# A change to a kernel

A Trainium2 kernel in raw Bass. Each change is traced through the code before it is run; then its result is given, and at the end why.

## The inputs

The reference program's inputs, by name, type and shape:

~~~text
x: float32 [8, 128, 512]
ctx_4096: float32 [8, 128, 512]
L0_attn_Wqkv: float32 [512, 384]
L0_attn_bqkv: float32 [384]
L0_attn_Wo: float32 [128, 512]
L0_attn_bo: float32 [512]
L0_ffn_W: float32 [512, 512]
L0_ffn_b: float32 [512]
L0_ffn_A: float32 [64, 512]
L0_ffn_B: float32 [512, 64]
L0_ffn_gate_w: float32 [4, 512]
L0_ffn_gate_b: float32 [4]
L1_attn_wq: float32 [512, 4096]
L1_attn_wk: float32 [512, 1024]
L1_attn_wv: float32 [512, 1024]
L1_attn_wo: float32 [4096, 512]
L1_xattn_Wq: float32 [512, 4096]
L1_xattn_bq: float32 [4096]
L1_xattn_Wkv: float32 [512, 2048]
L1_xattn_bkv: float32 [2048]
L1_xattn_Wo: float32 [4096, 512]
L1_xattn_bo: float32 [512]
L1_ffn_gate_w: float32 [8, 512]
L1_ffn_lora_A: float32 [8, 64, 512]
L1_ffn_lora_B: float32 [8, 512, 64]
~~~

## The kernel

This version passes the check below. Parts that the changes do not touch are left out, as marked.

~~~python
from contextlib import ExitStack
import concourse.bass as bass
from concourse import mybir
F32 = mybir.dt.float32
F32R = mybir.dt.float32r
U32 = mybir.dt.uint32
ALU = mybir.AluOpType
ACT = mybir.ActivationFunctionType
AX = mybir.AxisListType
P = 128
B = 8
D = 512
NC = D // P
TOK = B * P
HALF = TOK // 2
HB = B // 2
HD = 128
GROUPS = 8
REP = 4
TILES = 2 + REP
WT = TILES * D
WO = NC * D
NT, NO = WT // D, WO // D
RING = 5
K_TILE, V_TILE = 0, NT - 1
L0_K, L0_Q, L0_V, L0_RANKS, L0_OUT, L0_B = range(NT)
SLOT_ATTN, SLOT_XATTN, SLOT_MOE = 1, 1 + GROUPS, 1 + 2 * GROUPS
SLOTS = SLOT_MOE + 1
XH, XD = 8, 16
# ... lines 30 to 38 left out
def build(nc, x_in, ctx_in, w_tile, w_out, biases, consts, rows, out):
    with ExitStack() as stack:
        def sb(name, shape, dt=F32):
            return stack.enter_context(nc.sbuf_tensor(name, shape, dt))
        def sem(name):
            return stack.enter_context(nc.semaphore(name))
        x = sb("x", [P, B, D])
        xTh, xTl = sb("xTh", [P, NC, TOK], F32R), sb("xTl", [P, NC, TOK], F32R)
        cTh, cTl = sb("cTh", [P, NC, TOK], F32R), sb("cTl", [P, NC, TOK], F32R)
# ... lines 48 to 55 left out
        prob = sb("prob", [P, 2, D])
        sm = sb("sm", [P, 2, D])
        m1, m2 = sb("m1", [P, 2, D]), sb("m2", [P, 2, D])
        PTh, PTl = sb("PTh", [P, D], F32R), sb("PTl", [P, D], F32R)
        OTh, OTl = sb("OTh", [P, D], F32R), sb("OTl", [P, D], F32R)
        kvm = sb("kvm", [P, B, P + XH])
# ... lines 62 to 72 left out
        rden = sb("rden", [P, 2, NC, XH])
# ... lines 74 to 79 left out
        ps = stack.enter_context(nc.psum_tensor("ps", [P, 8, D], F32))
        pA = [ps[:, 0, :], ps[:, 1, :]]
        pS = [ps[:, 2, :], ps[:, 3, :]]
        pT = [ps[:, 4, :], ps[:, 5, :]]
        pO, pY = ps[:, 6, :], ps[:, 7, :]
        ident = cst[:, C_ID:C_ID + P]
        cosT = cst[:, C_COS:C_COS + P].unsqueeze(1).to_broadcast([P, HB, P])
        causal = cst[:, C_CAUSAL:C_CAUSAL + P].unsqueeze(1).to_broadcast([P, REP, P])
# ... lines 88 to 97 left out
        c_kv, c_rs, c_kvm = (sem("c_" + n) for n in ("kv", "rs", "kvm"))
# ... lines 99 to 108 left out
        def load_tile_chunk(sp, s, k):
            sp.dma_start(raw[:, (k + NO) % RING, :], w_tile[bass.ds(s, 1), k].rearrange("a p n -> p (a n)"))\
                .then_inc(raw_in[(k + NO) % RING], 16)
        def load_out_chunk(sp, s, k):
            sp.dma_start(raw[:, k, :], w_out[bass.ds(s, 1), k].rearrange("a p n -> p (a n)")).then_inc(raw_in[k], 16)
        def load_out_part(sp, s):
            for k in range(NO):
                sp.wait_ge(t_lo, s * NT + k + 2)
                load_out_chunk(sp, s, k)
        def load_next_tile_part(sp, s):
            for k in range(NT):
                if k == 0:
                    sp.wait_ge(t_lo, s * NT + NT)
                elif k < NT - 1:
                    sp.wait_ge(o_lo, s * NO + k)
# ... lines 124 to 126 left out
        def split_tile_hi(act, s, k, used=None):
            p = (k + NO) % RING
            act.wait_ge(raw_in[p], s * 32 + (32 if k == NT - 1 else 16))
            if used is not None:
                act.wait_ge(*used)
            act.activation(wth[:, k * D:(k + 1) * D], raw[:, p, :], ACT.Copy).then_inc(t_hi, 1)
        def split_tile_lo(pool, s, k):
            c = slice(k * D, (k + 1) * D)
            pool.wait_ge(t_hi, s * NT + k + 1)
            pool.tensor_tensor(wtl[:, c], raw[:, (k + NO) % RING, :], wth[:, c].bitcast(F32), ALU.subtract)\
                .then_inc(t_lo, 1)
        def split_out_hi(act, s, k):
            act.wait_ge(raw_in[k], s * 32 + 32)
            if k == 0 and not (isinstance(s, int) and s == 0):
                act.wait_ge(o_used, s)
            act.activation(woh[:, k * D:(k + 1) * D], raw[:, k, :], ACT.Copy).then_inc(o_hi, 1)
        def split_out_lo(eng, s, k):
            c = slice(k * D, (k + 1) * D)
            eng.wait_ge(o_hi, s * NO + k + 1)
            eng.tensor_tensor(wol[:, c], raw[:, k, :], woh[:, c].bitcast(F32), ALU.subtract).then_inc(o_lo, 1)
        def mm3(pe, o, wh, wl, xh, xl, first, last, before=None):
            mm = pe.matmul(o, wl, xh, start=first, stop=False)
            if before is not None:
                mm.then_inc(before, 1)
# ... lines 151 to 154 left out
        def tile_product(pe, o, t, half, src_h, src_l, before=None):
            cols = slice(half * HALF, (half + 1) * HALF)
            for c in range(NC):
                mm = mm3(pe, o, wt_tile(wth, c, t), wt_tile(wtl, c, t), src_h[:, c, cols], src_l[:, c, cols],
                         c == 0, c == NC - 1, before if c == 0 else None)
            return mm
        def turn_bank(k, b):
            return (pS if k in (attn.k, xattn.k) and b >= HB else pA)[b % 2]
        def turn_pe(pe, k, b):
# ... lines 164 to 169 left out
            for c in range(NC):
                t = pe.transpose(turn_bank(k, b)[:, c * P:(c + 1) * P], x[:, b, c * P:(c + 1) * P], ident)
            t.then_inc(xt_turned, 1)
        def turn_act(act, k, b):
            act.wait_ge(xt_turned, TURNS[k] + b + 1)
            act.activation(xTh[:, :, b * P:(b + 1) * P], four(turn_bank(k, b)), ACT.Copy).then_inc(xt_hi, 1)
# ... lines 176 to 184 left out
        def norm_stats(dve, k, b, summed=None):
# ... lines 186 to 190 left out
            if b % HB == HB - 1:
                h = slice(b - HB + 1, b + 1)
                dve.wait_ge(mv_ready, NORMS[k] + b + 1)
                if k < 2:
                    dve.tensor_scalar(shift[:, h], mv[:, h, 0], -1.0, None, ALU.mult)
                dve.tensor_scalar(vare[:, h], mv[:, h, 1], EPS, None, ALU.add).then_inc(var_ready, 1)
        def norm_pow(pool, k, half):
            h = slice(half * HB, (half + 1) * HB)
            pool.wait_ge(var_ready, HALVES[k] + half + 1)
            pool.tensor_tensor(rstd[:, h], vare[:, h], cst[:, C_POW:C_POW + HB], ALU.pow).then_inc(rstd_ready, 1)
        def norm_shift(pool, k, half):
            h = slice(half * HB, (half + 1) * HB)
            pool.wait_ge(rstd_ready, HALVES[k] + half + 1)
            pool.tensor_tensor(shift[:, h], shift[:, h], rstd[:, h], ALU.mult).then_inc(shift_ready, 1)
        def norm_apply_act(act, k, half):
            act.wait_ge(shift_ready, HALVES[k] + half + 1)
            for b in range(half * HB, (half + 1) * HB):
                act.activation(x[:, b, :], x[:, b, :], ACT.Identity, bias=shift[:, b:b + 1], scale=rstd[:, b:b + 1])\
                    .then_inc(normed, 1)
        def norm_apply(dve, k, half):
            dve.wait_ge(rstd_ready, HALVES[k] + half + 1)
            for b in range(half * HB, (half + 1) * HB):
                dve.tensor_scalar(x[:, b, :], x[:, b, :], mv[:, b, 0:1], rstd[:, b:b + 1], ALU.subtract, ALU.mult)\
                    .then_inc(normed, 1)
        class Softmax:
            def __init__(self, name):
                self.scores = sem(name + "_scores")
                self.masked = sem(name + "_masked") if name == "ga" else None
                self.max = sem(name + "_max")
                self.bias = sem(name + "_bias")
                self.exp = sem(name + "_exp")
                self.recip = sem(name + "_recip")
                self.prob = sem(name + "_prob")
        def soft_max(dve, sf, u, n, mask, s_free=None):
            dve.wait_ge(sf.scores, u + 1)
            src = four(pS[n])
            if mask:
                dve.tensor_tensor(four(sm[:, n, :]), src, causal, ALU.add).then_inc(sf.masked, 1)
                dve.wait_ge(sf.masked, u + 1)
                src = four(sm[:, n, :])
            dve.tensor_reduce(nmax[:, n, :], src, AX.X, ALU.max, negate=True).then_inc(sf.max, 1)
            dve.wait_ge(sf.max, u + 1)
            dve.tensor_scalar(nbias[:, n, :], nmax[:, n, :], SCALE, None, ALU.mult).then_inc(sf.bias, 1)
        def soft_exp(act, sf, u, n, mask):
            act.wait_ge(sf.bias, u + 1)
            for h in range(4):
                src = (sm[:, n, :] if mask else pS[n])[:, h * P:(h + 1) * P]
                a = act.activation(prob[:, n, h * P:(h + 1) * P], src, ACT.Exp, bias=nbias[:, n, h:h + 1],
                                   scale=SCALE, accum_out=esum[:, n, h:h + 1])
            a.then_inc(sf.exp, 1)
        def soft_recip(dve, sf, u, n):
            dve.wait_ge(sf.exp, u + 1)
            dve.reciprocal(rsum[:, n, :], esum[:, n, :]).then_inc(sf.recip, 1)
        def soft_norm(pool, sf, u, n):
            pool.wait_ge(sf.recip, u + 1)
            pool.tensor_tensor(four(prob[:, n, :]), four(prob[:, n, :]),
                               rsum[:, n, :].unsqueeze(2).to_broadcast([P, 4, P]), ALU.mult).then_inc(sf.prob, 1)
        l0 = Softmax("l0")
        a_ready, a_free = sem("l0_tile_ready"), sem("l0_tile_copied")
        l0_vturned, l0_vcopied = sem("l0_vturned"), sem("l0_vcopied")
        l0_pturned, l0_pcopied = sem("l0_pturned"), sem("l0_pcopied")
        l0_o, l0_ohi, l0_olo, l0_y = sem("l0_o"), sem("l0_ohi"), sem("l0_olo"), sem("l0_y")
        L0_TILES = [(t, half) for half in range(2) for t in (L0_K, L0_Q, L0_V)]
        def l0_bank(j):
            return pY if j < 3 else pA[j % 2]
        def l0_dst(t, half):
# ... lines 257 to 263 stand in the diff
        e_gate, e_gcopied, e_gturned = sem("e_gate"), sem("e_gcopied"), sem("e_gturned")
        e_up, e_diff, e_exp, e_hw = (sem("e_" + n) for n in ("up", "diff", "exp", "hw"))
        GATE_BANK = [pT[0], pA[0]]
        e_step = sem("e_step")
        e_scale = sem("e_scale")
        e_turned, e_hi, e_lo, e_y = (sem("e_" + n) for n in ("turned", "hi", "lo", "y"))
        def narrow_product(pe, bank, half, w0, n):
            xc = slice(half * HALF, (half + 1) * HALF)
            for c in range(NC):
                w = slice(w0 + c * P, w0 + c * P + n)
                mm = mm3(pe, bank[0:n, :], wth[:, w], wtl[:, w], xTh[:, c, xc], xTl[:, c, xc], c == 0, c == NC - 1)
            return mm
        def narrow_turn(pe, bank, half, n):
            for j in range(HB):
                t = pe.transpose(bank[:, j * P:j * P + n], prob[0:n, half, j * P:(j + 1) * P], ident[0:n, 0:n])
            return t
        def narrow_copy(act, bank, half, n):
            return act.activation(prob[0:n, half, :], bank[0:n, :], ACT.Copy)
        def cast4(ap, n):
            return ap.unsqueeze(2).to_broadcast([P, HB, n])
        def of_all(c, n):
            return cst[:, c:c + n].unsqueeze(1).to_broadcast([P, HB, n])
        def halves_of(bufs, half, rows=P):
            return bufs[2 * half][0:rows, :], bufs[2 * half + 1][0:rows, :]
        down_bufs = [PTh, PTl, OTh, OTl]
        def e_gates(pe, half):
            pe.wait_ge(xt_lo, TURNS[5] + (half + 1) * HB)
            if half == 0:
                pe.wait_ge(t_lo, SLOTS * NT)
            narrow_product(pe, GATE_BANK[half], half, NC * D, NE).then_inc(e_gate, 1)
        def e_gates_turn(pe, half):
            pe.wait_ge(e_gcopied, half + 1)
            narrow_turn(pe, GATE_BANK[half], half, NE).then_inc(e_gturned, 1)
        def e_gates_copy(act, half):
            act.wait_ge(e_gate, half + 1)
            narrow_copy(act, GATE_BANK[half], half, NE).then_inc(e_gcopied, 1)
        def e_hidden(pe, b):
            pe.wait_ge(xt_lo, TURNS[5] + b + 1)
            if b >= 2:
                pe.wait_ge(e_hw, b - 1)
            xc = slice(b * P, (b + 1) * P)
            for c in range(NC):
                w = slice(c * D, (c + 1) * D)
                mm = mm3(pe, pS[b % 2], xTh[:, c, xc], xTl[:, c, xc], wth[:, w], wtl[:, w], c == 0, c == NC - 1,
                         o_used if b == 1 and c == 0 else None)
            mm.then_inc(e_up, 1)
        def e_exps(act, half):
            act.wait_ge(e_diff, half + 1)
            act.activation(logit[:, :, :], logit[:, :, :], ACT.Exp).then_inc(e_exp, 1)
        def e_choose(dve, half):
            s0 = 14 * half
            lg = logit[:, :, :]
            bank = GATE_BANK[half].rearrange("p (j n) -> p j n", j=HB)[:, :, 0:NE]
            def first_best(n, src, one_hot, top, index):
# ... lines 318 to 321 left out
                dve.scalar_tensor_tensor(below[:, :, :], below[:, :, :], float(NE), of_all(C_IOTA, NE),
                                         ALU.mult, ALU.add).then_inc(e_step, 1)
# ... lines 324 to 334 left out
            dve.scalar_tensor_tensor(second[:, :, :], first[:, :, :], -4.0, lg, ALU.mult, ALU.add)\
# ... lines 336 to 341 left out
            dve.reciprocal(best[:, 5, :], best[:, 5, :]).then_inc(e_scale, 1)
            dve.tensor_tensor(lg, lg, first[:, :, :], ALU.mult).then_inc(e_scale, 1)
            dve.wait_ge(e_scale, 3 * half + 2)
            dve.tensor_tensor(weight[:, half, :, :], lg, cast4(best[:, 5, :], NE), ALU.mult).then_inc(e_scale, 1)
# ... lines 346 to 358 left out
        attn = Grouped("ga", SLOT_ATTN, 3, False)
# ... lines 360 to 395 left out
        def g_pe(pe, g, i, last, nxt):
# ... lines 397 to 417 left out
            def turn_p(b):
                pe.wait_ge(sf.prob, i * B + b + 1)
                turn(use(b), prob[:, b % 2, :])
            def scores(b):
# ... lines 422 to 425 left out
                for h in range(REP):
                    mm = pe.matmul(pS[b % 2][:, h * P:(h + 1) * P], qT[:, h, b * P:(b + 1) * P],
                                   KT[:, b * P:(b + 1) * P], start=True, stop=True)
                    if b == 0 and h == 0:
                        mm.then_inc(o_used, 1)
                mm.then_inc(sf.scores, 1)
# ... lines 432 to 435 left out
            def project(b):
                if b == 0:
                    pe.wait_ge(o_lo, i * NO + (g.slot + 1) * NO)
                pe.wait_ge(g.o_lo, i * B + b + 1)
                pe.wait_ge(g.y_added, i * B + b + 1)
                for h in range(REP):
                    c = slice(h * P, (h + 1) * P)
                    w = slice(h * D, (h + 1) * D)
                    mm = mm3(pe, pY, OTh[:, c], OTl[:, c], woh[:, w], wol[:, w], h == 0, h == REP - 1)
                mm.then_inc(g.y, 1)
# ... lines 446 to 454 left out
            for b in range(1, B):
# ... lines 456 to 465 left out
                elif not last:
# ... lines 467 to 479 left out
            elif g.cross:
# ... lines 481 to 486 left out
        def act_evacuate(act, g, t, half, bank, n, bias=None):
# ... lines 488 to 490 left out
            else:
                act.activation(tile_dst(t, half), bank, ACT.Copy).then_inc(g.vt, 1)
# ... lines 493 to 502 left out
        def g_act(act, g, i, last, nxt):
# ... lines 504 to 511 left out
            def split_high(n, o):
                act.wait_ge(g.turned, i * NU + n + 1)
                act.activation(o, four(pT[n % 2]), ACT.Copy).then_inc(g.t_hi, 1)
            def split_v(half):
                split_high(V1_USE if half else 0, Vh[:, half * HB:(half + 1) * HB, :])
            def exps(b):
# ... lines 518 to 521 left out
                for h in range(REP):
                    c = slice(h * P, (h + 1) * P)
                    src = pS[n][:, c] if g.cross else sm[:, n, c]
                    a = act.activation(prob[:, n, c], src, ACT.Exp, bias=nbias[:, n, h:h + 1],
                                       scale=SCALE, accum_out=esum[:, n, h:h + 1])
                a.then_inc(sf.exp, 1)
            def next_tile(k):
                split_tile_hi(act, i + (g.slot + 1), k, (g.tile_ready, i * TILES_OF + (NT + k + 1)))
            def out_chunks(ks):
                for k in ks:
                    split_out_hi(act, i + g.slot, k)
# ... lines 533 to 542 left out
            for b in range(B):
# ... lines 544 to 561 left out
                act.activation(OTh[:, :], pO, ACT.Copy).then_inc(g.o_hi, 1)
# ... lines 563 to 568 left out
        def dve_rope(dve, g, bank, ready, r, added_before):
# ... lines 570 to 573 left out
            dve.tensor_tensor(four(m1[:, n, :]), four(bank), cosT, ALU.mult)
            for a in range(2):
                s, d = slice((1 - a) * 64, (2 - a) * 64), slice(a * 64, a * 64 + 64)
                sn = cst[s, C_SIN:C_SIN + P].unsqueeze(1).to_broadcast([64, HB, P])
                op = dve.tensor_tensor(four(m2[d, n, :]), four(bank[s, :]), sn, ALU.mult)
# ... lines 579 to 583 left out
        def g_dve(dve, g, i, last, nxt):
# ... lines 585 to 608 left out
            def maxima(b):
# ... lines 610 to 618 left out
                dve.tensor_scalar(nbias[:, n, :], nmax[:, n, :], SCALE, None, ALU.mult).then_inc(sf.bias, 1)
            def recip(b):
                dve.wait_ge(sf.exp, i * B + b + 1)
                dve.reciprocal(rsum[:, b % 2, :], esum[:, b % 2, :]).then_inc(sf.recip, 1)
            def out_chunks(ks):
                for k in ks:
                    split_out_lo(dve, i + g.slot, k)
# ... lines 626 to 665 left out
        def pool_rope(pool, g, t, half, r, value):
            pool.wait_ge(g.rope_m, value)
            pool.tensor_tensor(tile_dst(t, half), m1[:, r % 2, :], m2[:, r % 2, :], ALU.add).then_inc(g.tile_done, 1)
# ... lines 669 to 672 left out
        def g_pool(pool, g, i, last, nxt):
# ... lines 674 to 678 left out
            def norm(b):
                n = b % 2
                pool.wait_ge(sf.recip, i * B + b + 1)
                pool.tensor_tensor(four(prob[:, n, :]), four(prob[:, n, :]),
                                   rsum[:, n, :].unsqueeze(2).to_broadcast([P, 4, P]), ALU.mult).then_inc(sf.prob, 1)
# ... lines 684 to 689 left out
            for b in range(1, B):
# ... lines 691 to 696 left out
                if last and b == HB:
                    norm_pow(pool, g.k, 0)
            if last:
                norm_pow(pool, g.k, 1)
# ... lines 701 to 729 left out
        def _(pe):
            pe.wait_ge(const_in, 16)
            def ctx_turn(b):
# ... lines 733 to 736 left out
                for c in range(NC):
                    cc = slice(c * P, (c + 1) * P)
                    pe.transpose(pT[b % 2][:, cc], prob[:, b % 2, cc], ident)
                    t = pe.transpose(pS[b % 2][:, cc], ctx_raw[:, b, cc], ident)
                t.then_inc(c_turned, 1)
            def ctx_kv(b):
# ... lines 743 to 746 left out
                for c in range(NC):
                    cc = slice(c * P, (c + 1) * P)
                    mm = pe.matmul(pO[:, 0:P], sm[:, b % 2, cc], m1[:, b % 2, cc], start=(c == 0), stop=(c == NC - 1))
                mm.then_inc(c_kv, 1)
# ... lines 751 to 757 left out
            def l0_scores(half):
# ... lines 759 to 761 left out
                for j in range(HB):
                    b = half * HB + j
                    mm = pe.matmul(pS[half][:, j * P:(j + 1) * P], qT[:, 0, b * P:(b + 1) * P],
                                   KT[:, b * P:(b + 1) * P], start=True, stop=True)
                mm.then_inc(l0.scores, 1)
# ... lines 767 to 769 left out
                    t = pe.transpose(pT[half][:, j * P:(j + 1) * P], VT[:, half, j * P:(j + 1) * P], ident)
                t.then_inc(l0_vturned, 1)
            def l0_pturn(half):
                pe.wait_ge(l0.prob, half + 1)
                pe.wait_ge(l0_vcopied, half + 1)
                for j in range(HB):
                    t = pe.transpose(pT[half][:, j * P:(j + 1) * P], prob[:, half, j * P:(j + 1) * P], ident)
                t.then_inc(l0_pturned, 1)
            def l0_values(half):
                pe.wait_ge(l0_pcopied, half + 1)
                if half:
                    pe.wait_ge(l0_olo, half)
                for j in range(HB):
                    c = slice(j * P, (j + 1) * P)
                    mm = pe.matmul(pO[:, c], m1[:, half, c], sm[:, half, c], start=True, stop=True)
                mm.then_inc(l0_o, 1)
            def l0_project(half, j):
                b = half * HB + j
                c, w = slice(j * P, (j + 1) * P), slice(L0_OUT * D, (L0_OUT + 1) * D)
                pe.wait_ge(l0_olo, half + 1)
                if b == 0:
                    pe.wait_ge(t_lo, L0_OUT + 1)
                    pe.wait_ge(a_free, 2 * 3)
                if b >= 2:
                    pe.wait_ge(added, ADDS[0] + b - 1)
                mm3(pe, pA[b % 2], OTh[:, c], OTl[:, c], wth[:, w], wtl[:, w], True, True).then_inc(l0_y, 1)
            for b in range(B):
                turn_pe(pe, 0, b)
                ctx_turn(b)
                if b:
                    ctx_kv(b - 1)
                if b >= 5:
                    l0_tile(b - 5)
            ctx_kv(B - 1)
            l0_tile(3)
            l0_scores(0)
            l0_vturn(0)
            l0_tile(4)
            l0_pturn(0)
            l0_tile(5)
            l0_values(0)
            l0_scores(1)
            l0_vturn(1)
            l0_project(0, 0)
            l0_project(0, 1)
            l0_project(0, 2)
            l0_pturn(1)
            l0_project(0, 3)
            l0_values(1)
            for j in range(HB):
                l0_project(1, j)
# ... lines 821 to 846 stand in the diff
            UP = [pS[0], pS[1], pO, pY]
            pe.wait_ge(t_lo, NT)
            pe.wait_ge(o_lo, NO)
            def f_ranks(half):
                pe.wait_ge(xt_lo, TURNS[2] + (half + 1) * HB)
                narrow_product(pe, pT[half], half, L0_RANKS * D, LR + NE0).then_inc(f_ah, 1)
            def f_ranks_turn(half):
                pe.wait_ge(f_acopied, half + 1)
                narrow_turn(pe, pT[half], half, LR + NE0).then_inc(f_aturned, 1)
            def f_up(b):
                pe.wait_ge(xt_lo, TURNS[2] + b + 1)
                if b >= 4:
                    pe.wait_ge(added, ADDS[2] + b - 3)
                xc = slice(b * P, (b + 1) * P)
                for c in range(NC):
                    w = slice(c * D, (c + 1) * D)
                    mm3(pe, UP[b % 4], xTh[:, c, xc], xTl[:, c, xc], woh[:, w], wol[:, w], c == 0, False)
            def f_turn(half):
                pe.wait_ge(f_hm, half + 1)
                for j in range(HB):
                    t = pe.transpose(pT[half][0:LR, j * P:(j + 1) * P], m1[:, half, j * LR:(j + 1) * LR], ident)
                t.then_inc(f_turned, 1)
            def f_down(b):
                pe.wait_ge(f_lo, b // HB + 1)
                c, w = slice((b % HB) * P, (b % HB + 1) * P), slice(L0_B * D, (L0_B + 1) * D)
                th, tl = halves_of(down_bufs, b // HB, LR)
                mm3(pe, UP[b % 4], th[:, c], tl[:, c], wth[0:LR, w], wtl[0:LR, w], False, True).then_inc(f_y, 1)
            f_ranks(0)
            f_up(0)
            f_ranks_turn(0)
            f_up(1)
            for b in range(HB, B):
                turn_pe(pe, 2, b)
            for b in range(B):
                if b % HB == 0:
                    f_turn(b // HB)
                if b < B - 2:
                    f_up(b + 2)
                if b == 0:
                    f_ranks(1)
                if b == 1:
                    f_ranks_turn(1)
                if b >= B - 2:
                    for c in (0, 1) if b == B - 2 else (2, 3):
                        turn_pe(pe, attn.k, c)
                f_down(b)
            pe_rest(pe, attn, range(NT))
            grouped(pe, g_pe, attn, (xattn.k, xattn))
            grouped(pe, g_pe, xattn, (5, None))
            def e_turn(b):
# ... lines 897 to 899 left out
                for c in range(NC):
                    t = pe.transpose(pT[b % 2][:, c * P:(c + 1) * P], m1[:, b % 2, c * P:(c + 1) * P], ident)
                t.then_inc(e_turned, 1)
            def e_down(b):
# ... lines 904 to 907 left out
                for c in range(NC):
                    cc, w = slice(c * P, (c + 1) * P), slice(c * D, (c + 1) * D)
                    mm = mm3(pe, ps[:, 6 + b % 2, :], th[:, cc], tl[:, cc], woh[:, w], wol[:, w], c == 0, c == NC - 1)
                mm.then_inc(e_y, 1)
# ... lines 912 to 920 left out
            for b in range(B):
# ... lines 922 to 929 left out
                if b == 0:
                    pe.wait_ge(o_lo, SLOTS * NO)
                e_down(b)
        @block.scalar
        def _(act):
            def ctx_exp(b):
                act.wait_ge(c_max, b + 1)
                if b >= 2:
                    act.wait_ge(c_turned, b - 1)
                act.activation(prob[:, b % 2, :], ctx_raw[:, b, :], ACT.Exp, bias=cmax[:, b:b + 1],
                               accum_out=csum[:, b:b + 1]).then_inc(c_exp, 1)
            def l0_evacuate(j):
                t, half = L0_TILES[j]
                act.wait_ge(a_ready, j + 1)
                act.activation(l0_dst(t, half), l0_bank(j), ACT.Identity, bias=tbias[:, t:t + 1]).then_inc(a_free, 1)
            def l0_vcopy(half):
                act.wait_ge(l0_vturned, half + 1)
                act.activation(m1[:, half, :], pT[half], ACT.Copy).then_inc(l0_vcopied, 1)
            def l0_pcopy(half):
                act.wait_ge(l0_pturned, half + 1)
                act.activation(sm[:, half, :], pT[half], ACT.Copy).then_inc(l0_pcopied, 1)
            def l0_out(half):
                act.wait_ge(l0_o, half + 1)
                if half:
                    act.wait_ge(l0_y, HB)
                act.activation(OTh[:, :], pO, ACT.Copy).then_inc(l0_ohi, 1)
            ctx_exp(0)
            for b in range(B):
                turn_act(act, 0, b)
                if b < B - 1:
                    ctx_exp(b + 1)
                act.wait_ge(c_turned, b + 1)
                act.activation(cTh[:, :, b * P:(b + 1) * P], four(pS[b % 2]), ACT.Copy).then_inc(c_act, 1)
                if b >= 2:
                    act.wait_ge(c_kv, b - 1)
                act.activation(sm[:, b % 2, :], pT[b % 2], ACT.Copy).then_inc(c_keys, 1)
                if b < NT - 1:
                    split_tile_hi(act, 0, b)
                if b == 5:
                    act.wait_ge(bias_in, 16)
                if b >= 5:
                    l0_evacuate(b - 5)
            l0_evacuate(3)
            soft_exp(act, l0, 0, 0, False)
            l0_vcopy(0)
            l0_evacuate(4)
            l0_pcopy(0)
            l0_evacuate(5)
            l0_out(0)
            soft_exp(act, l0, 1, 1, False)
            l0_vcopy(1)
            split_tile_hi(act, 0, NT - 1)
            split_out_hi(act, 0, 0)
            l0_pcopy(1)
# ... lines 984 to 1002 stand in the diff
            for b in range(HB):
                turn_act(act, 2, b)
            norm_apply_act(act, 1, 1)
            f_ranks_copy(0)
            for b in range(HB, B):
                turn_act(act, 2, b)
            def f_split(half):
                act.wait_ge(f_turned, half + 1)
                act.activation(halves_of(down_bufs, half, LR)[0], pT[half][0:LR, :], ACT.Copy).then_inc(f_hi, 1)
            f_split(0)
            f_ranks_copy(1)
            for k in range(L0_RANKS, NT - 1):
                split_tile_hi(act, SLOT_ATTN, k, (f_ah, 2))
            f_split(1)
            act.wait_ge(res_ready, BIASES[2] + B)
            act.dma_start(row[:, 0:D], rows[R_BO5:R_BO5 + D].partition_broadcast(P)).then_inc(row_in, 16)
            for b in range(HB):
                turn_act(act, attn.k, b)
            split_tile_hi(act, SLOT_ATTN, NT - 1, (f_y, B))
            act_rest(act, attn, range(NT))
            grouped(act, g_act, attn, (xattn.k, xattn))
            grouped(act, g_act, xattn, (5, None))
            for k in range(NO):
                split_out_hi(act, SLOT_MOE, k)
            turn_act(act, 5, 4)
            turn_act(act, 5, 5)
            for b in range(B):
                if b == 1:
                    turn_act(act, 5, 6)
                    turn_act(act, 5, 7)
                act.wait_ge(e_turned, b + 1)
                act.activation(halves_of(down_bufs, b % 2)[0], pT[b % 2], ACT.Copy).then_inc(e_hi, 1)
                if b == 1:
                    e_gates_copy(act, 1)
                if b == 2:
                    e_exps(act, 1)
        @block.vector
        def _(dve):
            dve.wait_ge(const_in, 16)
            for b in range(B):
                op = dve.tensor_copy(kvm[:, b, P:P + XH], cst[:, C_GROUP:C_GROUP + XH])
            op.then_inc(c_set, 1)
            def ctx_max(b):
                dve.wait_ge(ctx_loaded[b], 16)
                dve.tensor_reduce(cmax[:, b:b + 1], ctx_raw[:, b, :], AX.X, ALU.max, negate=True).then_inc(c_max, 1)
            def ctx_kvm(b):
                dve.wait_ge(c_exp, b + 1)
                dve.reciprocal(crs[:, b:b + 1], csum[:, b:b + 1]).then_inc(c_rs, 1)
                dve.wait_ge(c_rs, b + 1)
                dve.wait_ge(c_kv, b + 1)
                dve.scalar_tensor_tensor(kvm[:, b, 0:P], pO[:, 0:P], crs[:, b:b + 1], cst[:, C_BLOCK:C_BLOCK + P],
                                         ALU.mult, ALU.mult).then_inc(c_kvm, 1)
            def l0_out_low(half):
                dve.wait_ge(l0_ohi, half + 1)
                dve.tensor_tensor(OTl[:, :], pO, OTh[:, :].bitcast(F32), ALU.subtract).then_inc(l0_olo, 1)
            def l0_add(b):
                dve.wait_ge(l0_y, b + 1)
                dve.wait_ge(res_ready, BIASES[0] + b + 1)
                dve.tensor_tensor(x[:, b, :], pA[b % 2], x[:, b, :], ALU.add).then_inc(added, 1)
                norm_stats(dve, 0, b)
            ctx_max(0)
            ctx_max(1)
            for b in range(B):
                if b < B - 2:
                    ctx_max(b + 2)
                turn_dve(dve, 0, b)
                dve.wait_ge(c_act, b + 1)
                dve.tensor_tensor(cTl[:, :, b * P:(b + 1) * P], four(pS[b % 2]),
                                  cTh[:, :, b * P:(b + 1) * P].bitcast(F32), ALU.subtract).then_inc(c_low, 1)
                if b:
                    ctx_kvm(b - 1)
            ctx_kvm(B - 1)
            soft_max(dve, l0, 0, 0, False)
            soft_recip(dve, l0, 0, 0)
            l0_out_low(0)
            soft_max(dve, l0, 1, 1, False)
            l0_add(0)
            soft_recip(dve, l0, 1, 1)
            for b in range(1, HB):
                l0_add(b)
# ... lines 1083 to 1106 stand in the diff
                dve.wait_ge(x2_turned, b + 1)
                dve.tensor_tensor(x[:, b, :], ps[:, 6 + b % 2, :], x[:, b, :], ALU.add).then_inc(added, 1)
                norm_stats(dve, 1, b)
            dve.wait_ge(row_in, 32)
            def f_choose(half):
                s0 = 6 * half
                four_seqs = pT[half].rearrange("p (j n) -> p j n", j=HB)
                lg, bl = logit[:, :, 0:NE0], below[:, :, 0:NE0]
                top, index = best[:, 0, :], best[:, 1, :]
                dve.wait_ge(f_aturned, half + 1)
                dve.tensor_tensor(lg, four_seqs[:, :, LR:LR + NE0],
                                  row[:, D:D + NE0].unsqueeze(1).to_broadcast([P, HB, NE0]), ALU.add)\
                    .then_inc(f_step, 1)
                dve.wait_ge(f_step, s0 + 1)
                dve.tensor_reduce(top, lg, AX.X, ALU.max).then_inc(f_step, 1)
                dve.wait_ge(f_step, s0 + 2)
                dve.tensor_tensor(bl, lg, cast4(top, NE0), ALU.is_lt).then_inc(f_step, 1)
                dve.wait_ge(f_step, s0 + 3)
                dve.scalar_tensor_tensor(bl, bl, float(NE), of_all(C_IOTA, NE0), ALU.mult, ALU.add).then_inc(f_step, 1)
                dve.wait_ge(f_step, s0 + 4)
                dve.tensor_reduce(index, bl, AX.X, ALU.min).then_inc(f_step, 1)
                dve.wait_ge(f_step, s0 + 5)
                dve.tensor_tensor(keep[:, :, :], of_all(C_SEG, LR), cast4(index, LR), ALU.is_le).then_inc(f_step, 1)
                dve.wait_ge(f_step, s0 + 6)
                dve.tensor_tensor(m1[:, half, 0:HB * LR].rearrange("p (j r) -> p j r", j=HB), keep[:, :, :],
                                  four_seqs[:, :, 0:LR], ALU.mult).then_inc(f_hm, 1)
            f_choose(0)
            for b in range(HB, B):
                turn_dve(dve, 2, b)
            for b in range(B):
                if b % HB == 0:
                    dve.wait_ge(f_hi, b // HB + 1)
                    th, tl = halves_of(down_bufs, b // HB, LR)
                    dve.tensor_tensor(tl, pT[b // HB][0:LR, :], th.bitcast(F32), ALU.subtract).then_inc(f_lo, 1)
                if b == 1:
                    f_choose(1)
                if b >= B - 2:
                    for c in (0, 1) if b == B - 2 else (2, 3):
                        turn_dve(dve, attn.k, c)
                dve.wait_ge(f_y, b + 1)
                dve.wait_ge(res_ready, BIASES[2] + b + 1)
                dve.tensor_tensor(x[:, b, :], [pS[0], pS[1], pO, pY][b % 4], x[:, b, :], ALU.add).then_inc(added, 1)
                norm_stats(dve, 2, b)
                if b == 4:
                    norm_apply(dve, 2, 0)
            dve_first(dve, attn, range(2))
            norm_apply(dve, 2, 1)
            for k in range(2, NT):
                dve_first(dve, attn, [k])
                for b in TURNS_AFTER.get(k, ()):
                    turn_dve(dve, attn.k, b)
# ... lines 1158 to 1161 left out
            def e_weigh(b):
# ... lines 1163 to 1165 left out
                if b >= 2:
                    dve.wait_ge(e_turned, b - 1)
                dve.tensor_tensor(m1[:, b % 2, :].rearrange("p (e r) -> p e r", e=NE),
                                  pS[b % 2].rearrange("p (e r) -> p e r", e=NE),
                                  weight[:, b // HB, b % HB, :].unsqueeze(2).to_broadcast([P, NE, D // NE]),
                                  ALU.mult).then_inc(e_hw, 1)
            def e_split(b):
                dve.wait_ge(e_hi, b + 1)
                th, tl = halves_of(down_bufs, b % 2)
                dve.tensor_tensor(tl, pT[b % 2], th.bitcast(F32), ALU.subtract).then_inc(e_lo, 1)
            norm_apply(dve, xattn.k, 1)
            e_weigh(0)
            turn_dve(dve, 5, 4)
            turn_dve(dve, 5, 5)
            e_split(0)
            turn_dve(dve, 5, 6)
            turn_dve(dve, 5, 7)
            e_weigh(1)
            for b in range(B):
                if b < B - 2:
                    e_weigh(b + 2)
                if b < B - 1:
                    e_split(b + 1)
                dve.wait_ge(e_y, b + 1)
                dve.tensor_tensor(x[:, b, :], ps[:, 6 + b % 2, :], x[:, b, :], ALU.add).then_inc(added, 1)
                norm_stats(dve, 5, b)
                if b == 1:
                    e_choose(dve, 1)
                if b == B - 2:
                    norm_apply(dve, 5, 0)
            norm_apply(dve, 5, 1)
        @block.gpsimd
        def _(pool):
            pool.wait_ge(const_in, 16)
            for b in range(B):
                bc = slice(b * P, (b + 1) * P)
                pool.wait_ge(c_low, b + 1)
                if b >= 2:
                    pool.wait_ge(c_kv, b - 1)
                pool.tensor_tensor(four(m1[:, b % 2, :]), cTh[:, :, bc].bitcast(F32), cTl[:, :, bc].bitcast(F32), ALU.add)\
                    .then_inc(c_copied, 1)
                if b < NT - 1:
                    split_tile_lo(pool, 0, b)
            for b in range(HB):
                residual_bias(pool, 0, b, 2)
            soft_norm(pool, l0, 0, 0)
            for b in range(HB, B):
                residual_bias(pool, 0, b, 2)
            soft_norm(pool, l0, 1, 1)
            split_tile_lo(pool, 0, NT - 1)
# ... lines 1216 to 1229 stand in the diff
                residual_bias(pool, 2, b, 3)
            for k in range(L0_RANKS, NT - 1):
                split_tile_lo(pool, SLOT_ATTN, k)
            norm_pow(pool, 2, 0)
            norm_pow(pool, 2, 1)
            split_tile_lo(pool, SLOT_ATTN, NT - 1)
            pool_first(pool, attn, range(NT))
            grouped(pool, g_pool, attn, (xattn.k, xattn))
            for b in range(B):
                residual_bias(pool, xattn.k, b, 4)
            grouped(pool, g_pool, xattn, (5, None))
            for k in range(NO):
                split_out_lo(pool, SLOT_MOE, k)
            norm_pow(pool, 5, 0)
            norm_pow(pool, 5, 1)
def constants():
    import numpy as np
    c = np.zeros((P, CONSTS), np.float32)
    c[:, C_ID:C_ID + P] = np.eye(P)
    inv = 1.0 / 500000.0 ** (np.arange(0, HD, 2, dtype=np.float64) / HD)
    wavelen = 2.0 * np.pi / inv
    smooth = (1024 / wavelen - 1.0) / (4.0 - 1.0)
    scaled = np.where(wavelen > 1024 / 1.0, inv / 8.0, inv)
    mid = (wavelen <= 1024 / 1.0) & (wavelen >= 1024 / 4.0)
    scaled = np.where(mid, (1 - smooth) * inv / 8.0 + smooth * inv, scaled).astype(np.float32)
    emb = np.arange(P, dtype=np.float32)[:, None] * scaled[None, :]
    cos, sin = np.cos(emb).T, np.sin(emb).T
    c[:, C_COS:C_COS + P] = np.concatenate([cos, cos])
    c[:, C_SIN:C_SIN + P] = np.concatenate([sin, -sin])
    c[:, C_CAUSAL:C_CAUSAL + P] = np.where(np.tril(np.ones((P, P))) > 0, 0.0, NEG)
    head = np.arange(P) // XD
    c[:, C_BLOCK:C_BLOCK + P] = head[:, None] == head[None, :]
    c[:, C_GROUP:C_GROUP + XH] = head[:, None] == np.arange(XH)[None, :]
    c[:, C_SEG:C_SEG + LR] = np.searchsorted([8, 16, 32, 64], np.arange(LR), side="right")
    c[:, C_IOTA:C_IOTA + NE] = np.arange(NE)
    c[:, C_POW:C_POW + 8] = -0.5
    return c
def chunks(w):
    return w.reshape(-1, P, w.shape[1]).transpose(1, 0, 2)
def layout(a):
    import numpy as np
    wt = np.zeros((SLOTS, NT, P, D), np.float32)
    wo = np.zeros((SLOTS, NO, P, D), np.float32)
    bias = np.zeros((P, SLOTS, 8), np.float32)
    def tile(s, t, w):
        wt[s, t] = chunks(w).reshape(P, D)
    def columns(w, n):
        return w[:, n * P:(n + 1) * P]
    for t, n in ((L0_K, 1), (L0_V, 2), (L0_Q, 0)):
        tile(0, t, columns(a["L0_attn_Wqkv"], n))
        bias[:, 0, t] = a["L0_attn_bqkv"][n * P:(n + 1) * P]
    wt[0, L0_OUT] = a["L0_attn_Wo"]
    ranks = wt[0, L0_RANKS].reshape(P, NC, P)
# ... lines 1283 to 1285 left out
    wo[0] = a["L0_ffn_W"].T.reshape(NO, P, D)
    for g in range(GROUPS):
        s = SLOT_ATTN + g
# ... lines 1289 to 1292 left out
        wo[s] = a["L1_attn_wo"][g * D:(g + 1) * D].reshape(NO, P, D)
# ... lines 1294 to 1301 left out
        wo[s] = a["L1_xattn_Wo"][g * D:(g + 1) * D].reshape(NO, P, D)
    s = SLOT_MOE
    wt[s, :NC] = a["L1_ffn_lora_A"].reshape(D, D).T.reshape(NC, P, D)
    wt[s, NC].reshape(P, NC, P)[:, :, :NE] = chunks(a["L1_ffn_gate_w"].T)
    wo[s] = a["L1_ffn_lora_B"].transpose(0, 2, 1).reshape(NO, P, D)
# ... lines 1307 to 1324 left out
~~~

## The check

Each version is built for the chip and then run in the instruction-level simulator with its race detector on. The run must end, and the outputs must be finite and agree with the reference within bounds. A version can fail by a data race, a semaphore race, a deadlock, NaN or inf, wrong values, a read of memory that it has not written, or a refusal by the build. The simulator fills memory that was never written with NaN and refuses most reads of bytes that still belong to an earlier tile.

## Change 1, to the kernel above

~~~diff
--- before.py
+++ after.py
@@ -257,7 +257,12 @@
             c = slice(half * HALF, (half + 1) * HALF)
             return {L0_K: KT[:, c], L0_V: VT[:, half, :], L0_Q: qT[:, 0, c]}[t]
         x2_exp, x2_num, x2_rden = sem("x2_exp"), sem("x2_num"), sem("x2_rden")
-        x2_mul, x2_turned = sem("x2_mul"), sem("x2_turned")
+        x2_copied, x2_mul, x2_turned = sem("x2_copied"), sem("x2_mul"), sem("x2_turned")
+        def x2_banks(b):
+            pair = 2 + 2 * (b % 2)
+            return ps[:, pair:pair + 2, 0:2 * (P + XH)].rearrange("p k (c w) -> p k c w", c=2)
+        def by_chunk(buf, b):
+            return buf[:, b % 2].rearrange("p (k c) w -> p k c w", k=2)
         f_ah, f_acopied, f_aturned, f_hm = (sem("f_" + n) for n in ("ah", "acopied", "aturned", "hm"))
         f_step = sem("f_step")
         f_turned, f_hi, f_lo, f_y = (sem("f_" + n) for n in ("turned", "hi", "lo", "y"))
@@ -821,26 +826,27 @@
             def x2_product(b):
                 pe.wait_ge(x2_exp, b + 1)
                 if b >= 2:
-                    pe.wait_ge(x2_mul, 2 * (b - 1))
-                pair = 2 + 2 * (b % 2)
+                    pe.wait_ge(x2_copied, b - 1)
+                    pe.wait_ge(x2_rden, b - 1)
                 for c in range(NC):
-                    o = ps[:, pair + c // 2, (c % 2) * (P + XH):(c % 2 + 1) * (P + XH)]
-                    mm = pe.matmul(o, prob[:, b % 2, c * P:(c + 1) * P], kvm[:, b, :], start=True, stop=True)
+                    mm = pe.matmul(x2_banks(b)[:, c // 2, c % 2, :], prob[:, b % 2, c * P:(c + 1) * P], kvm[:, b, :], start=True, stop=True)
                 mm.then_inc(x2_num, 1)
             def x2_turn(b):
-                pe.wait_ge(x2_mul, 2 * (b + 1))
+                pe.wait_ge(x2_mul, b + 1)
                 if b >= 2:
                     pe.wait_ge(added, ADDS[1] + b - 1)
                 for c in range(NC):
                     t = pe.transpose(ps[:, 6 + b % 2, c * P:(c + 1) * P], m2[:, b % 2, c * P:(c + 1) * P], ident)
                 t.then_inc(x2_turned, 1)
-            for b in range(B):
-                x2_product(b)
-                if b == B - 1:
+            x2_product(0)
+            x2_product(1)
+            for b in range(B - 1):
+                if b < B - 2:
+                    x2_product(b + 2)
+                if b == B - 2:
                     turn_pe(pe, 2, 0)
                     turn_pe(pe, 2, 1)
-                if b:
-                    x2_turn(b - 1)
+                x2_turn(b)
             turn_pe(pe, 2, 2)
             turn_pe(pe, 2, 3)
             x2_turn(B - 1)
@@ -984,19 +990,30 @@
             l0_out(1)
             act.wait_ge(res_ready, BIASES[0] + B)
             act.dma_start(row[:, 0:D], rows[R_B1:R_B1 + D].partition_broadcast(P)).then_inc(row_in, 16)
-            norm_apply_act(act, 0, 0)
-            for b in range(B):
-                if b == HB:
-                    norm_apply_act(act, 0, 1)
+            def x2_exps(b):
                 act.wait_ge(normed, NORMS[0] + b + 1)
                 if b >= 2:
                     act.wait_ge(x2_num, b - 1)
                 act.activation(prob[:, b % 2, :], x[:, b, :], ACT.Exp).then_inc(x2_exp, 1)
-                if 1 <= b < NO:
-                    split_out_hi(act, 0, b)
-                elif HB <= b < HB + L0_RANKS:
-                    split_tile_hi(act, SLOT_ATTN, b - HB, (l0_y, B))
-            norm_apply_act(act, 1, 0)
+            norm_apply_act(act, 0, 0)
+            x2_exps(0)
+            x2_exps(1)
+            for b in range(B):
+                if b == 2:
+                    norm_apply_act(act, 0, 1)
+                if b < B - 2:
+                    x2_exps(b + 2)
+                act.wait_ge(x2_num, b + 1)
+                if b >= 2:
+                    act.wait_ge(x2_mul, b - 1)
+                act.activation(m1[:, b % 2, :].rearrange("p (k c w) -> p k c w", k=2, c=2), x2_banks(b)[:, :, :, 0:P],
+                               ACT.Copy).then_inc(x2_copied, 1)
+                if b < NO - 1:
+                    split_out_hi(act, 0, b + 1)
+                elif b < NO - 1 + L0_RANKS:
+                    split_tile_hi(act, SLOT_ATTN, b - (NO - 1), (l0_y, B))
+                if b == 6:
+                    norm_apply_act(act, 1, 0)
             def f_ranks_copy(half):
                 act.wait_ge(f_ah, half + 1)
                 narrow_copy(act, pT[half], half, LR + NE0).then_inc(f_acopied, 1)
@@ -1083,24 +1100,16 @@
             l0_out_low(1)
             for b in range(HB, B):
                 l0_add(b)
-            def x2_divide(b):
-                pair = 2 + 2 * (b % 2)
+            def x2_recip(b):
                 dve.wait_ge(x2_num, b + 1)
-                both = ps[:, pair:pair + 2, 0:2 * (P + XH)].rearrange("p k (c w) -> p k c w", c=2)
-                dve.reciprocal(rden[:, b % 2, :, :].rearrange("p (k c) g -> p k c g", k=2), both[:, :, :, P:P + XH])\
-                    .then_inc(x2_rden, 1)
-                dve.wait_ge(x2_rden, b + 1)
-                if b >= 2:
-                    dve.wait_ge(x2_turned, b - 1)
-                for k in range(2):
-                    o = m2[:, b % 2, 2 * k * P:2 * (k + 1) * P].rearrange("p (c g e) -> p c g e", c=2, g=XH)
-                    i0 = both[:, k, :, 0:P].rearrange("p c (g e) -> p c g e", g=XH)
-                    r = rden[:, b % 2, 2 * k:2 * k + 2, :].unsqueeze(3).to_broadcast([P, 2, XH, XD])
-                    dve.tensor_tensor(o, i0, r, ALU.mult).then_inc(x2_mul, 1)
-            x2_divide(0)
-            for b in range(B):
-                if b < B - 1:
-                    x2_divide(b + 1)
+                if b >= 2:
+                    dve.wait_ge(x2_mul, b - 1)
+                dve.reciprocal(by_chunk(rden, b), x2_banks(b)[:, :, :, P:P + XH]).then_inc(x2_rden, 1)
+            x2_recip(0)
+            x2_recip(1)
+            for b in range(B):
+                if b < B - 2:
+                    x2_recip(b + 2)
                 if b >= B - 2:
                     for c in (0, 1) if b == B - 2 else (2, 3):
                         turn_dve(dve, 2, c)
@@ -1216,14 +1225,26 @@
             split_out_lo(pool, 0, 0)
             norm_pow(pool, 0, 0)
             norm_shift(pool, 0, 0)
-            for k in range(1, NO):
-                split_out_lo(pool, 0, k)
+            def x2_weigh(b):
+                pool.wait_ge(x2_copied, b + 1)
+                pool.wait_ge(x2_rden, b + 1)
+                if b >= 2:
+                    pool.wait_ge(x2_turned, b - 1)
+                pool.tensor_tensor(m2[:, b % 2, :].rearrange("p (g e) -> p g e", e=XD),
+                                   m1[:, b % 2, :].rearrange("p (g e) -> p g e", e=XD),
+                                   rden[:, b % 2].rearrange("p c g -> p (c g)").unsqueeze(2).to_broadcast([P, NC * XH, XD]),
+                                   ALU.mult).then_inc(x2_mul, 1)
             norm_pow(pool, 0, 1)
             norm_shift(pool, 0, 1)
+            for b in range(B):
+                x2_weigh(b)
+                if b < NO - 1:
+                    split_out_lo(pool, 0, b + 1)
+                if b == HB:
+                    norm_pow(pool, 1, 0)
+                    norm_shift(pool, 1, 0)
             for k in range(L0_RANKS):
                 split_tile_lo(pool, SLOT_ATTN, k)
-            norm_pow(pool, 1, 0)
-            norm_shift(pool, 1, 0)
             norm_pow(pool, 1, 1)
             norm_shift(pool, 1, 1)
             for b in range(B):
~~~

### Trace

1. Hunks in order.
- Setup adds semaphore `x2_copied`, view `x2_banks(b)` (banks 2,3 for even b, 4,5 for odd b, columns 0:272) and `by_chunk`.
- PE: `x2_product` now waits on `x2_copied` and `x2_rden`. `x2_turn` waits on `x2_mul` at b+1. Products run two ahead.
- ACT: `x2_exps` runs two ahead, and a new copy takes PSUM into `m1[:, b % 2, :]`. `split_out_hi`, `split_tile_hi` and two of the `norm_apply_act` calls move.
- DVE: `x2_divide` becomes `x2_recip`, which only writes `rden`.
- Pool: `x2_weigh` multiplies `m1` by `rden` into `m2`. `norm_pow`, `norm_shift` and `split_out_lo` move.

2. Shapes. P+XH = 136, so 2*136 = 272 splits as c=2, w=136, inside a 512-column bank. `x2_banks(b)[:, c // 2, c % 2, :]` gives the same bank and columns as the removed `o`. Each matmul has `start=True, stop=True`, so clearing the bank's bits harms no accumulation. The ACT operands are both [128,2,2,128]. In `rden`, the `(c g)` index is c*8+g over 32 groups of 16, and m1 column c*128+g*16+e matches it. Pool touches only SBUF (m1, rden, m2), so the rule that GpSimd cannot reach PSUM holds.

3. Are m1, m2 and rden overwritten too early?
- Copy b=0 waits `x2_num` 1. PE issues `l0_values(1)`, the last reader of the old m1, before `x2_product(0)`, and the Trainium skill (TensorE) has matmuls complete in program order.
- Copy b=2 waits `x2_mul` 1, so weigh(0) has read slot 0. Copy 7 waits 6, meaning weigh(5).
- `x2_recip(2)` also waits `x2_mul` 1 before rewriting rden slot 0.
- weigh(2) waits `x2_turned` 1, so the m2 slot 0 transpose is done.
- weigh(b) waits both `x2_copied` and `x2_rden` at b+1, so its inputs are written.
- `f_choose` later writes m1 on DVE after `x2_turned` 8, which follows `x2_mul` 8.

4. prob and the product banks. `x2_exps(2)` waits `x2_num` 1, so product 0 has read prob slot 0. `x2_product(2)` rewrites banks 2,3 after `x2_copied` 1 and `x2_rden` 1, so both readers of pair 0 are done. Product 7 waits 6 and 6, covering pair 5. Before product 0, the l0 readers of banks 2 to 5 precede `x2_exps(0)` through the `l0` chain and `l0_pcopy(1)`. After product 7, `f_ranks(0)` and `f_up` follow `xt_lo` for turn 3, which comes after copy 7 on ACT and recip 7 on DVE.

5. Does the reordered schedule deadlock? First trips: ACT issues exps 0 and 1, then at b=0 exps 2 (x2_num 1), copy 0 and `split_out_hi(0, 1)`. PE has product 0, product 1, product 2, turn 0. DVE has recip 0, 1, 2, with recip 2 needing `x2_mul` 1 from weigh(0). Pool reaches weigh(0) after `norm_pow(pool, 0, 1)`, which needs `var_ready` from DVE's `l0_add(7)`. That precedes `x2_recip(0)`, so nothing cycles.

6. Middle trip. ACT at b=2 runs `norm_apply_act(act, 0, 1)`, whose `shift_ready` came before weigh(0). Exps 4 follow; copy 2 needs `x2_mul` 1. Pool's `split_out_lo(pool, 0, b + 1)` at b=0,1,2 needs o_hi 2,3,4, which ACT gives at b=0,1,2. ACT at b=3,4,5 splits tiles 0,1,2; raw slots 4,0,1 need `t_lo` 6, o_lo 1 and o_lo 2, all reached. At b=4 Pool stops in `norm_pow(pool, 1, 0)` until DVE finishes add 3. That needs recip 5 (x2_num 6, x2_mul 4) and turn 3 (x2_mul 4). Product 5 needs x2_exp 6 from ACT's b=3. None of these waits for weigh(5).

7. Last trips. ACT at b=6 does copy 6 (x2_num 7, x2_mul 5), then `norm_apply_act(act, 1, 0)`, released by Pool's b=4. PE at b=6 runs `turn_pe(pe, 2, 0)` and `turn_pe(pe, 2, 1)`, then turn 6 after weigh(6), which needs copied 7 and turned 5. ACT's copy 7 needs x2_num 8 and x2_mul 6, then `turn_act(act, 2, 0)` releases DVE's `turn_dve(dve, 2, 0)`. The inner waits of `turn_pe` and `turn_dve` are left out, so they are not judged. The printed waits form no cycle.

8. Does any semaphore have mixed producers? `x2_copied` is incremented only by ACT, `x2_rden` only by DVE and `x2_mul` only by Pool, once per b. The thresholds b+1 and b-1 match those counts, and the old factor 2 is gone from every printed wait.

9. Now the two readers of one product pair. ACT: `act.wait_ge(x2_num, b + 1)`, then an activation reading `x2_banks(b)[:, :, :, 0:P]`. DVE: `dve.wait_ge(x2_num, b + 1)`, then a reciprocal reading `x2_banks(b)[:, :, :, P:P + XH]`. For b=0 both address banks 2,3 on all 128 partitions, columns 0:128 and 136:264 against 128:136 and 264:272. Is one ordered after the other? `x2_recip` has no wait on `x2_copied`, and the copy has no wait on `x2_rden`.

10. Does another chain order them by chance? For b=0, DVE may reach recip late, after `l0_add(7)`, while ACT is released as soon as `x2_num` reaches 1; no semaphore leads from copy 0 to recip 0. For b=4, both wait x2_num 5 and `x2_mul` 3 (weigh 2), identical release conditions. For b=7, both wait x2_num 8 and x2_mul 6. Nothing sequences the pair at any b.

11. Do disjoint columns excuse it? The Trainium skill (PSUM) says bank access by two different engines collides per bank and 32-partition quadrant, disjoint columns included, and that a ScalarE read against a VectorE read raises `PSUM_COLLISION` too. The removed code had only DVE reading these pairs after PE. The neighbouring split pairs (`l0_out` then `l0_out_low` by `l0_ohi`) put a semaphore between the ACT and DVE reads of a bank. The new pair does not.

12. Weighing. Buffers, counts and queue order close; values would be right if reads were harmless. What remains is the unordered ACT and DVE access to banks 2,3 and 4,5 on every b, a PSUM bank conflict. The open point is whether the race detector reports a read against a read; the chip's stated rule does count it. The forecast is a bank conflict, met first at b=0 or at the later trips with identical release conditions.

Verdict before the run: it fails with a data race (chance of passing: 40 in 100).

### Result

The version failed with a data race.

~~~text
PsumBankConflict: PSUM bank conflict (core 0): DVE READ(ps) and the earlier Activation READ(ps) both use PSUM bank 2, partitions 0-31, and nothing orders them: the earlier instruction is Activation instruction #68 and engine DVE is only synchronized with Activation instructions through #65.
Prior Instruction I-3212 : ACT Activation wait:S[x2_num]>=1 out=[dt.float32@m1_set:[[1024, 128], [1, 512]]] in=[dt.float32@ps_set+1024:[[4096, 128], [512, 2], [136, 2], [1, 128]], 0, 1, 0] func=ActivationFunctionType.Copy  update:S[x2_copied]++1
Current Instruction I-4300 : DVE Reciprocal wait:S[x2_num]>=1 out=[dt.float32@rden_set:[[64, 128], [1, 32]]] in=[dt.float32@ps_set+1152:[[4096, 128], [512, 2], [136, 2], [1, 8]]]  update:S[x2_rden]++1
~~~

## Trying a fix

Steps 9 to 11 found it. The bank 2 readers are the b=0 copy (I-3212) and reciprocal (I-4300), both released by `x2_num` 1. DVE, synchronized only through #65, must also wait for the copy, #68; `x2_copied` at b+1 orders every pair.

~~~diff
--- before.py
+++ after.py
@@ -1102,4 +1102,5 @@
                 l0_add(b)
             def x2_recip(b):
+                dve.wait_ge(x2_copied, b + 1)
                 dve.wait_ge(x2_num, b + 1)
                 if b >= 2:
~~~

Each reciprocal now follows its copy, and `x2_product(b + 2)` already waits for both readers. No printed wait of a copy reaches its own reciprocal: copy 7 needs weigh 5, and `norm_apply_act(act, 1, 0)` needs add 3, which follows only recip 5. Counts stay b+1. The remaining risk is a cycle through left-out waits or another fault hidden by the first message; it looks small. Chance of passing: 88 in 100.

The patched version passed the check.

The run confirms that a wait for the same copy ends the conflict and that no left-out wait closes a cycle; the patched version was not run on a chip. The patch cures the fault. It gives up the overlap of a copy with its own reciprocal, which any order between them must. The order could instead run the other way, with a wait on `x2_rden` before ACT's copy; that version was not run. The reciprocal's `x2_num` wait is now implied.

## Why change 1 failed

The deciding rule is in the Trainium skill's page on PSUM: accesses by two different engines to one bank × quadrant must be ordered, disjoint columns and read against read included. Before the change only DVE read the `x2` products in these pairs, after PE's `x2_num`.

A chip can be harmed: the same page reports that overlapping ScalarE and VectorE reads raise `PSUM_COLLISION`, mostly with wrong data. Whether the two reads overlap in this kernel on silicon was not run.

The trace in hindsight. Steps 9 to 11 decided it and hold.

Step 12 left open whether the detector reports a read against a read; the result settles that it does. Step 7 set aside the unprinted inner waits of `turn_pe` and `turn_dve`; the patched version's pass shows that they close no cycle with the added wait. No second fault showed.

To carry over. When two of TensorE, ScalarE and VectorE use one bank × quadrant of PSUM, look for an order from one engine's access to the other's, by one semaphore or through a chain of waits. Two reads of disjoint columns that are released by the same matmul count, with no other order between them, still conflict.
